# DLRM tower with CIN: tidying of long statements and of the wait in front of the high-part split of the embeddings

A Trainium2 kernel in raw Bass, reviewed for correctness before it was run.

## The reference

~~~python
import numpy as np
import jax
import jax.numpy as jnp
def _softmax(x, axis=-1):
    return jax.nn.softmax(x, axis=axis)
def _gelu(x):
    return jax.nn.gelu(x, approximate=True)
def _silu(x):
    return jax.nn.silu(x)
def _sigmoid(x):
    return jax.nn.sigmoid(x)
def _layernorm(x, axis=-1, eps=1e-05):
    m = jnp.mean(x, axis=axis, keepdims=True)
    v = jnp.var(x, axis=axis, keepdims=True)
    return (x - m) / jnp.sqrt(v + eps)
def _scatter_add(tgt, idx, src, axis=0):
    return tgt.at[idx].add(src)
def _segment_sum(src, seg, n):
    return jax.ops.segment_sum(src, seg, n)
kernel_name = 'mk_dlrm_tower_d1_rec_r8_6db859'
def setup_inputs(seed: int=0):
    np.random.seed(seed)
    _w = jnp.asarray
    def _rec_inputs():
        import jax
        import jax.numpy as jnp
        _tk = jax.random.key(seed)
        dense_ctx = jax.random.normal(jax.random.fold_in(_tk, 190), (1024, 16), jnp.float32)
        ids = jnp.stack([jax.random.randint(jax.random.fold_in(_tk, 200 + f), (1024,), 0, v, jnp.int32) for f, v in enumerate([125000, 1000, 1000, 1000, 12500, 12500, 1250, 1250, 1250, 125000, 125000, 12500, 1250, 12500, 12500, 1250, 1250, 1000, 1250, 125000, 1000, 12500, 1250, 125000])], axis=1)
        tbl_0 = 0.05 * jax.random.normal(jax.random.fold_in(_tk, 500 + 0), (125000, 16), jnp.float32)
        tbl_1 = 0.05 * jax.random.normal(jax.random.fold_in(_tk, 500 + 1), (1000, 16), jnp.float32)
        tbl_2 = 0.05 * jax.random.normal(jax.random.fold_in(_tk, 500 + 2), (1000, 16), jnp.float32)
        tbl_3 = 0.05 * jax.random.normal(jax.random.fold_in(_tk, 500 + 3), (1000, 16), jnp.float32)
        tbl_4 = 0.05 * jax.random.normal(jax.random.fold_in(_tk, 500 + 4), (12500, 16), jnp.float32)
        tbl_5 = 0.05 * jax.random.normal(jax.random.fold_in(_tk, 500 + 5), (12500, 16), jnp.float32)
        tbl_6 = 0.05 * jax.random.normal(jax.random.fold_in(_tk, 500 + 6), (1250, 16), jnp.float32)
        tbl_7 = 0.05 * jax.random.normal(jax.random.fold_in(_tk, 500 + 7), (1250, 16), jnp.float32)
        tbl_8 = 0.05 * jax.random.normal(jax.random.fold_in(_tk, 500 + 8), (1250, 16), jnp.float32)
        tbl_9 = 0.05 * jax.random.normal(jax.random.fold_in(_tk, 500 + 9), (125000, 16), jnp.float32)
        tbl_10 = 0.05 * jax.random.normal(jax.random.fold_in(_tk, 500 + 10), (125000, 16), jnp.float32)
        tbl_11 = 0.05 * jax.random.normal(jax.random.fold_in(_tk, 500 + 11), (12500, 16), jnp.float32)
        tbl_12 = 0.05 * jax.random.normal(jax.random.fold_in(_tk, 500 + 12), (1250, 16), jnp.float32)
        tbl_13 = 0.05 * jax.random.normal(jax.random.fold_in(_tk, 500 + 13), (12500, 16), jnp.float32)
        tbl_14 = 0.05 * jax.random.normal(jax.random.fold_in(_tk, 500 + 14), (12500, 16), jnp.float32)
        tbl_15 = 0.05 * jax.random.normal(jax.random.fold_in(_tk, 500 + 15), (1250, 16), jnp.float32)
        tbl_16 = 0.05 * jax.random.normal(jax.random.fold_in(_tk, 500 + 16), (1250, 16), jnp.float32)
        tbl_17 = 0.05 * jax.random.normal(jax.random.fold_in(_tk, 500 + 17), (1000, 16), jnp.float32)
        tbl_18 = 0.05 * jax.random.normal(jax.random.fold_in(_tk, 500 + 18), (1250, 16), jnp.float32)
        tbl_19 = 0.05 * jax.random.normal(jax.random.fold_in(_tk, 500 + 19), (125000, 16), jnp.float32)
        tbl_20 = 0.05 * jax.random.normal(jax.random.fold_in(_tk, 500 + 20), (1000, 16), jnp.float32)
        tbl_21 = 0.05 * jax.random.normal(jax.random.fold_in(_tk, 500 + 21), (12500, 16), jnp.float32)
        tbl_22 = 0.05 * jax.random.normal(jax.random.fold_in(_tk, 500 + 22), (1250, 16), jnp.float32)
        tbl_23 = 0.05 * jax.random.normal(jax.random.fold_in(_tk, 500 + 23), (125000, 16), jnp.float32)
        _rk = jax.random.fold_in(_tk, 7)
        W_top1 = 0.0693375 * jax.random.normal(jax.random.fold_in(_tk, 801), (208, 512), jnp.float32)
        W_top2 = 0.0441942 * jax.random.normal(jax.random.fold_in(_tk, 802), (512, 256), jnp.float32)
        W_top3 = 0.0625 * jax.random.normal(jax.random.fold_in(_tk, 803), (256, 1), jnp.float32)
        b_top1 = jnp.zeros((512,), jnp.float32)
        b_top2 = jnp.zeros((256,), jnp.float32)
        return (dense_ctx, ids, tbl_0, tbl_1, tbl_2, tbl_3, tbl_4, tbl_5, tbl_6, tbl_7, tbl_8, tbl_9, tbl_10, tbl_11, tbl_12, tbl_13, tbl_14, tbl_15, tbl_16, tbl_17, tbl_18, tbl_19, tbl_20, tbl_21, tbl_22, tbl_23, W_top1, b_top1, W_top2, b_top2, W_top3)
    dense_ctx, ids, tbl_0, tbl_1, tbl_2, tbl_3, tbl_4, tbl_5, tbl_6, tbl_7, tbl_8, tbl_9, tbl_10, tbl_11, tbl_12, tbl_13, tbl_14, tbl_15, tbl_16, tbl_17, tbl_18, tbl_19, tbl_20, tbl_21, tbl_22, tbl_23, W_top1, b_top1, W_top2, b_top2, W_top3 = _rec_inputs()
    def _L0_rec_setup():
        import jax, jax.numpy as jnp
        import numpy as np
        B, F, D = (512, 24, 16)
        LAYER_SIZES = [64, 64, 64]
        def _cin_forward(X0, Ws):
            F_ = X0.shape[1]
            Xk = X0
            outs = []
            for W in Ws:
                H_prev = Xk.shape[1]
                Wr = W.reshape(F_, H_prev, W.shape[1])
                Xk = jnp.einsum('bfd,bhd,fho->bod', X0, Xk, Wr)
                outs.append(Xk.sum(axis=2))
            return jnp.concatenate(outs, axis=1)
        key = jax.random.key(seed)
        k0, k1, k2, k3 = jax.random.split(key, 4)
        X0 = jax.random.normal(k0, (B, F, D), dtype=jnp.float32)
        prev = F
        Ws = []
        for k, h in zip((k1, k2, k3), LAYER_SIZES):
            Ws.append(jax.random.normal(k, (prev * F, h), dtype=jnp.float32) * 0.01)
            prev = h
        return {'X0': X0, 'W0': Ws[0], 'W1': Ws[1], 'W2': Ws[2]}
    _L0_rec_all = _L0_rec_setup()
    _L0_rec_in = {k: v for k, v in _L0_rec_all.items() if k in ('W0', 'W1', 'W2')}
    del _L0_rec_all
    return {'dense_ctx': dense_ctx, 'ids': ids, 'tbl_0': tbl_0, 'tbl_1': tbl_1, 'tbl_2': tbl_2, 'tbl_3': tbl_3, 'tbl_4': tbl_4, 'tbl_5': tbl_5, 'tbl_6': tbl_6, 'tbl_7': tbl_7, 'tbl_8': tbl_8, 'tbl_9': tbl_9, 'tbl_10': tbl_10, 'tbl_11': tbl_11, 'tbl_12': tbl_12, 'tbl_13': tbl_13, 'tbl_14': tbl_14, 'tbl_15': tbl_15, 'tbl_16': tbl_16, 'tbl_17': tbl_17, 'tbl_18': tbl_18, 'tbl_19': tbl_19, 'tbl_20': tbl_20, 'tbl_21': tbl_21, 'tbl_22': tbl_22, 'tbl_23': tbl_23, 'W_top1': W_top1, 'b_top1': b_top1, 'W_top2': W_top2, 'b_top2': b_top2, 'W_top3': W_top3, 'L0_rec_W0': _L0_rec_in['W0'], 'L0_rec_W1': _L0_rec_in['W1'], 'L0_rec_W2': _L0_rec_in['W2']}
def reference(dense_ctx, ids, tbl_0, tbl_1, tbl_2, tbl_3, tbl_4, tbl_5, tbl_6, tbl_7, tbl_8, tbl_9, tbl_10, tbl_11, tbl_12, tbl_13, tbl_14, tbl_15, tbl_16, tbl_17, tbl_18, tbl_19, tbl_20, tbl_21, tbl_22, tbl_23, W_top1, b_top1, W_top2, b_top2, W_top3, L0_rec_W0, L0_rec_W1, L0_rec_W2):
    import jax
    import jax.numpy as jnp
    def _L0_rec_ref(X0, W0, W1, W2):
        import jax, jax.numpy as jnp
        import numpy as np
        B, F, D = (512, 24, 16)
        LAYER_SIZES = [64, 64, 64]
        def _cin_forward(X0, Ws):
            F_ = X0.shape[1]
            Xk = X0
            outs = []
            for W in Ws:
                H_prev = Xk.shape[1]
                Wr = W.reshape(F_, H_prev, W.shape[1])
                Xk = jnp.einsum('bfd,bhd,fho->bod', X0, Xk, Wr)
                outs.append(Xk.sum(axis=2))
            return jnp.concatenate(outs, axis=1)
        return _cin_forward(X0, (W0, W1, W2))
    e = jnp.stack([tbl_0[ids[:, 0]], tbl_1[ids[:, 1]], tbl_2[ids[:, 2]], tbl_3[ids[:, 3]], tbl_4[ids[:, 4]], tbl_5[ids[:, 5]], tbl_6[ids[:, 6]], tbl_7[ids[:, 7]], tbl_8[ids[:, 8]], tbl_9[ids[:, 9]], tbl_10[ids[:, 10]], tbl_11[ids[:, 11]], tbl_12[ids[:, 12]], tbl_13[ids[:, 13]], tbl_14[ids[:, 14]], tbl_15[ids[:, 15]], tbl_16[ids[:, 16]], tbl_17[ids[:, 17]], tbl_18[ids[:, 18]], tbl_19[ids[:, 19]], tbl_20[ids[:, 20]], tbl_21[ids[:, 21]], tbl_22[ids[:, 22]], tbl_23[ids[:, 23]]], axis=1)
    z = _L0_rec_ref(e, L0_rec_W0, L0_rec_W1, L0_rec_W2)
    z = z.reshape(z.shape[0], -1)
    h = jnp.concatenate([z, dense_ctx], axis=1)
    h = jnp.maximum(h @ W_top1 + b_top1, 0.0)
    h = jnp.maximum(h @ W_top2 + b_top2, 0.0)
    y = h @ W_top3
    return y
_drawn_inputs = setup_inputs
def setup_inputs(seed=0):
    import zlib
    import numpy as np
    out = dict(_drawn_inputs(seed))
    spreads = {'b_top1': (0.0, 0.1), 'b_top2': (0.0, 0.1)}
    factors = {'tbl_0': 8.0,
     'tbl_1': 8.0,
     'tbl_2': 8.0,
     'tbl_3': 8.0,
     'tbl_4': 8.0,
     'tbl_5': 8.0,
     'tbl_6': 8.0,
     'tbl_7': 8.0,
     'tbl_8': 8.0,
     'tbl_9': 8.0,
     'tbl_10': 8.0,
     'tbl_11': 8.0,
     'tbl_12': 8.0,
     'tbl_13': 8.0,
     'tbl_14': 8.0,
     'tbl_15': 8.0,
     'tbl_16': 8.0,
     'tbl_17': 8.0,
     'tbl_18': 8.0,
     'tbl_19': 8.0,
     'tbl_20': 8.0,
     'tbl_21': 8.0,
     'tbl_22': 8.0,
     'tbl_23': 8.0,
     'L0_rec_W0': 8.0,
     'L0_rec_W1': 8.0,
     'L0_rec_W2': 8.0}
    for name, (base, spread) in spreads.items():
        noise = np.random.default_rng([zlib.crc32(name.encode()), seed]).standard_normal(out[name].shape)
        drawn = base * np.exp(spread * noise) if base else spread * noise
        out[name] = jnp.asarray(drawn.astype(out[name].dtype))
    for name, factor in factors.items():
        out[name] = (out[name] * factor).astype(out[name].dtype)
    return out
~~~

## The kernel before

This version passed the check below.

~~~python
from contextlib import ExitStack
import concourse.bass as bass
from concourse import mybir
ALU = mybir.AluOpType
ACT = mybir.ActivationFunctionType
F32 = mybir.dt.float32
BF16 = mybir.dt.bfloat16
I32 = mybir.dt.int32
AX_X = mybir.AxisListType.X
B, F, D, H = 1024, 24, 16, 64
N_TABLES = F
DENSE = 16
TOP1, TOP2 = 512, 256
P = 128
NBLK = B // P
HS = P // 2
NU = 2 * NBLK
DH = D // 2
NT = DH * HS
FP = 2
NC = F // FP
GRP = 8
NG = HS // GRP
GC = F + 1
SHIFTS = [[1, 2, 3, 4, 5], [6, 7, 8, 9, 10], [11, 0, 12]]
ROWS0 = [F * len(s) for s in SHIFTS]
BOTH = [ROWS0[0], ROWS0[1], F]
R0 = ROWS0[0]
NPART = 3
FR = NPART * F
SEL1 = 0
SEL0 = SEL1 + NC * P
SELT = SEL0 + 4 * R0
IDENT = SELT + F
MASK = IDENT + P
N_CONST = MASK + GRP
ORDER = ["c0", "c1", "c2", "c3", "c4", "c5", "a", "b0", "c6", "b1", "b2", "c7", "c8", "c9", "c10", "c11"]
GROUPS = [["c1", "c2"], ["c4", "c5"], ["c6", "c7", "c8"], ["c9", "c10", "c11"]]
SPREAD = [w for group in GROUPS for w in group]
LAST = [w for w in ORDER if w[0] == "c"]
HEAD = ["a", "b0", "b1", "b2"]
def numbers(order):
    return {w: n for n, w in enumerate(w for w in order if w != "a")}
def ring_numbers(order):
    return {w: n for n, w in enumerate(w for w in order if w not in SPREAD)}
NUMBER, RING = numbers(ORDER), ring_numbers(ORDER)
NZ = 5
LAG = 3
WARM_FROM = 19
WARM = {"gathers": 24, "xp": 4, "a0": 2, "b0": 2, "b1": 2, "x1": 8}
def cin_tower(nc, t, out):
    with ExitStack() as ctx:
        def sb(name, shape, dt=F32):
            return ctx.enter_context(nc.sbuf_tensor(name, shape, dt))
        def sem(name):
            return ctx.enter_context(nc.semaphore(name))
        ids_sb = sb("ids_sb", [P, NBLK * F], I32)
        idx = sb("idx", [P, F], I32)
        emb = sb("emb", [P, F, D])
        tick = sb("tick", [1, 1])
        consts = sb("consts", [P, N_CONST])
        sel = sb("sel", [P, MASK], BF16)
        parts = sb("parts", [P, D, NPART, F], BF16)
        rest = sb("rest", [P, F, D])
        xp = sb("xp", [FR, P, D], BF16)
        a0 = sb("a0", [P, 2, NT])
        x1 = sb("x1", [P, 2, 2, NT])
        ab = sb("ab", [P, len(SPREAD), 2 * NT])
        prod = sb("prod", [P, NZ, 2, NT])
        x2 = sb("x2", [P, HS, D])
        x2t = sb("x2t", [P, NG, P])
        bd = sb("bd", [P, NG, 2, GRP, GC])
        gram = sb("gram", [P, NC + 1, 2, HS])
        z1h = sb("z1h", [P, 2, HS])
        z3b = sb("z3b", [H, P])
        za = sb("za", [P, B])
        zb = sb("zb", [H + DENSE, B])
        w0 = sb("w0", [P, 3, H])
        w0t = sb("w0t", [P, 3, H])
        w1 = sb("w1", [P, NC, H])
        w2 = sb("w2", [P, NC, H])
        wt1a = sb("wt1a", [P, TOP1])
        wt1b = sb("wt1b", [H + DENSE, TOP1])
        wt2 = sb("wt2", [P, TOP1 // P, TOP2])
        wt3 = sb("wt3", [P, TOP2 // P])
        bt1 = sb("bt1", [P, TOP1 // P])
        bt2 = sb("bt2", [P, TOP2 // P])
        dense = sb("dense", [P, NBLK, DENSE])
        h1 = sb("h1", [P, TOP1 // P, B])
        h2 = sb("h2", [P, TOP2 // P, B])
        y = sb("y", [P, NBLK])
        ps = ctx.enter_context(nc.psum_tensor("ps", [P, 8, 512], F32))
        X1B, X2B, M0, M1 = 4, 5, 6, 7
        ids_loaded = sem("ids_loaded")
        consts_loaded = sem("consts_loaded")
        cin_loaded = sem("cin_loaded")
        dense_loaded = sem("dense_loaded")
        top_loaded = sem("top_loaded")
        idx_ready = sem("idx_ready")
        gathered = sem("gathered")
        nearly_gathered = sem("nearly_gathered")
        sel_ready = sem("sel_ready")
        w0_ready = sem("w0_ready")
        bd_ones = sem("bd_ones")
        high_split = sem("high_split")
        rest_ready = sem("rest_ready")
        mid_split = sem("mid_split")
        low_split = sem("low_split")
        xp_ready = sem("xp_ready")
        xp_copied = sem("xp_copied")
        filled = sem("filled")
        a0_copied = sem("a0_copied")
        x0_stored = sem("x0_stored")
        spread = [sem(f"spread_{n}") for n in range(len(GROUPS))]
        shared = sem("shared")
        multiplied = sem("multiplied")
        summed = sem("summed")
        x1_copied = sem("x1_copied")
        z1_reduced = sem("z1_reduced")
        z1_added = sem("z1_added")
        x2_copied = sem("x2_copied")
        x0t_ready = sem("x0t_ready")
        bd_built = sem("bd_built")
        x2t_ready = sem("x2t_ready")
        x2t_copied = sem("x2t_copied")
        gram_ready = sem("gram_ready")
        gram_copied = sem("gram_copied")
        z2_copied = sem("z2_copied")
        z3_ready = sem("z3_ready")
        z3b_copied = sem("z3b_copied")
        z3_added = sem("z3_added")
        dense_turned = sem("dense_turned")
        dense_copied = sem("dense_copied")
        h1_ready = sem("h1_ready")
        h1_copied = sem("h1_copied")
        h2_ready = sem("h2_ready")
        h2_copied = sem("h2_copied")
        y_ready = sem("y_ready")
        y_copied = sem("y_copied")
        stored = sem("stored")
        ident = consts[:, IDENT:IDENT + P]
        mask = consts[:, MASK:MASK + GRP]
        def fills_before(u):
            return len(HEAD) + len(RING) * u
        def products_before(u):
            return len(HEAD) - 1 + len(NUMBER) * u
        def slot(r):
            return 2 * (r % 2)
        def head_xp(share):
            d = DH // 2 * share
            return (xp[:, :, d:d + DH // 2].rearrange("r s d -> r d s"),
                    ps[0:FR, M0 + share, 0:P * DH // 4].bitcast(BF16).rearrange("r (d s) -> r d s", s=P))
        def head_a0(share):
            return a0[0:R0, share, :], ps[0:R0, share, :]
        def head_x1(twice, p):
            return x1[HS * twice:HS * twice + H, 0, p, :], ps[HS * p:HS * p + H, X1B, :]
        block = ctx.enter_context(nc.Block())
        @block.sync
        def _(sp):
            sp.dma_start(ids_sb[:, :], t["ids"].rearrange("(s k) f -> s (k f)", k=NBLK)).then_inc(ids_loaded, 16)
            sp.dma_start(consts[:, :], t["consts"]).then_inc(consts_loaded, 16)
            for j, w in ((0, w0), (1, w0t)):
                sp.dma_start(w[0:R0, 0:2, :], t["W0_pairs"][j, 0:2 * R0, :].rearrange("(c r) o -> r c o", c=2)
                             ).then_inc(cin_loaded, 16)
                sp.dma_start(w[0:ROWS0[2], 2, :], t["W0_pairs"][j, 2 * R0:2 * R0 + ROWS0[2], :]
                             ).then_inc(cin_loaded, 16)
            sp.dma_start(w1[:, :, :], t["L0_rec_W1"].rearrange("(c r) o -> r c o", r=P)).then_inc(cin_loaded, 16)
            sp.dma_start(w2[:, :, :], t["L0_rec_W2"].rearrange("(c r) o -> r c o", r=P)).then_inc(cin_loaded, 16)
            sp.dma_start(dense[:, :, :], t["dense_ctx"].rearrange("(s k) c -> s k c", k=NBLK)).then_inc(dense_loaded, 16)
            for rows, src in ((slice(0, H), H), (slice(H, P), 0)):
                sp.dma_start(wt1a[rows, :], t["W_top1"][src:src + H, :]).then_inc(top_loaded, 16)
            sp.dma_start(wt1b[:, :], t["W_top1"][P:P + H + DENSE, :]).then_inc(top_loaded, 16)
            sp.dma_start(wt2[:, :, :], t["W_top2"].rearrange("(r c) m -> r c m", r=P)).then_inc(top_loaded, 16)
            sp.dma_start(wt3[:, :], t["W_top3"].rearrange("(r c) m -> r (c m)", r=P)).then_inc(top_loaded, 16)
            sp.dma_start(bt1[:, :], t["b_top1"].rearrange("(r c) -> r c", r=P)).then_inc(top_loaded, 16)
            sp.dma_start(bt2[:, :], t["b_top2"].rearrange("(r c) -> r c", r=P)).then_inc(top_loaded, 16)
            def spread_x0(u, par, first=False):
                sp.wait_ge(a0_copied, u + 1)
                sp.dma_start(t["x0d"][par, :, :, :].rearrange("c f n -> (c f) n"), a0[0:F, :, :].rearrange("f p n -> f (p n)")).then_inc(x0_stored, 16)
                sp.wait_ge(x0_stored, 16 * u + 16)
                for n, group in enumerate(GROUPS):
                    if not first and n > 0:
                        sp.wait_ge(multiplied, products_before(u - 1) + NUMBER[group[-1]] + 1)
                    j, c = SPREAD.index(group[0]), int(group[0][1:])
                    for f2 in range(FP):
                        sp.dma_start(ab[H * f2:H * f2 + H, j:j + len(group), :],
                                     t["x0d"][par:par + 1, c:c + len(group), f2, :].to_broadcast([H, len(group), 2 * NT])
                                     ).then_inc(spread[n], 16)
            sp.wait_ge(shared, 2)
            spread_x0(0, 0, first=True)
            with sp.Fori(0, NBLK - 1) as i:
                spread_x0(2 * i + 1, 1)
                spread_x0(2 * i + 2, 0)
            spread_x0(NU - 1, 1)
            sp.wait_ge(y_copied, 1)
            sp.dma_start(out.rearrange("(s k) a -> s (k a)", k=NBLK), y[:, :]).then_inc(stored, 16)
            sp.wait_ge(stored, 16)
        N_CIN, N_TOP = 6 * 16, 7 * 16
        @block.gpsimd
        def _(pool):
            def gather(ids, first=False):
                for f in range(F):
                    if first and f == WARM_FROM:
                        pool.memset(tick[:, :], 0.0).then_inc(nearly_gathered, 1)
                    pool.indirect_dma_start(emb[:, f, :], None, t[f"tbl_{f}"],
                                            bass.IndirectOffsetOnAxis(ap=ids[:, f:f + 1], axis=0)
                                            ).then_inc(gathered, 16)
            pool.wait_ge(ids_loaded, 16)
            gather(ids_sb, first=True)
            pool.wait_ge(low_split, 1)
            pool.tensor_copy(idx[:, :], ids_sb[:, F:2 * F]).then_inc(idx_ready, 1)
            pool.wait_ge(idx_ready, 1)
            with pool.Fori(1, NBLK - 1) as k:
                gather(idx)
                pool.wait_ge(low_split, k + 1)
                pool.tensor_copy(idx[:, :], ids_sb[:, bass.ds(k * F + F, F)]).then_inc(idx_ready, 1)
                pool.wait_ge(idx_ready, k + 1)
            gather(idx)
        @block.scalar
        def _(act):
            def split_high(k):
                act.wait_ge(gathered, (k + 1) * (16 * F))
                act.wait_ge(xp_ready, 2 * k)
                nc.scalar.activation(parts[:, :, 0, :], emb[:, :, :].rearrange("s f d -> s d f"),
                                     ACT.Copy).then_inc(high_split, 1)
            def split_mid(k):
                act.wait_ge(rest_ready, k + 1)
                nc.scalar.activation(parts[:, :, 1, :], rest[:, :, :].rearrange("s f d -> s d f"),
                                     ACT.Copy).then_inc(mid_split, 1)
            def copy_xp(k, h):
                act.wait_ge(xp_ready, 2 * k + h + 1)
                nc.scalar.activation(xp[:, :, DH * h:DH * h + DH].rearrange("r s d -> r d s"),
                                     ps[0:FR, M1, :].bitcast(BF16).rearrange("r (d s) -> r d s", s=P),
                                     ACT.Copy).then_inc(xp_copied, 1)
            def copy_a0(u, n, r):
                act.wait_ge(filled, n + 1)
                s = slot(r)
                nc.scalar.activation(a0[0:R0, :, :], ps[0:R0, s:s + 2, :], ACT.Copy).then_inc(a0_copied, 1)
            def copy_x1(u, par):
                act.wait_ge(summed, products_before(u - 1) + NUMBER["b2"] + 1)
                for twice in range(2):
                    for p in range(2):
                        ins = nc.scalar.activation(x1[HS * twice:HS * twice + H, par, p, :],
                                                   ps[HS * p:HS * p + H, X1B, :], ACT.Copy)
                ins.then_inc(x1_copied, 1)
            def copy_x2(u, h, last=False):
                act.wait_ge(summed, products_before(u) + (NC if last else len(NUMBER)))
                nc.scalar.activation(x2[:, :, DH * h:DH * h + DH], ps[:, X2B, :].rearrange("r (s d) -> r s d", d=DH),
                                     ACT.Copy).then_inc(x2_copied, 1)
            def build_bd(k):
                act.wait_ge(x0t_ready, k + 1)
                for j in range(GRP):
                    ins = nc.scalar.activation(bd[:, :, :, j, 0:F].rearrange("r g p f -> r (g p) f"),
                                               ps[:, M0, 0:NG * 2 * F].rearrange("r (a f) -> r a f", f=F),
                                               ACT.Copy, scale=mask[:, j:j + 1])
                ins.then_inc(bd_built, 1)
            def copy_x2t(k, j):
                act.wait_ge(x2t_ready, 2 * k + j + 1)
                nc.scalar.activation(x2t[:, 4 * j:4 * j + 4, :].rearrange("r g c -> r (g c)"), ps[:, M0 + j, :],
                                     ACT.Copy).then_inc(x2t_copied, 1)
            def copy_gram(k, j):
                act.wait_ge(gram_ready, 4 * k + j + 1)
                n = 2 * GRP
                for p in range(2):
                    g = ps[HS * p:HS * p + H, M0 + j % 2, 0:n * GC].rearrange("r (s f) -> r s f", f=GC)
                    for f2 in range(FP):
                        ins = nc.scalar.activation(
                            gram[H * f2:H * f2 + H, 0:NC + 1 - f2, p, n * j:n * j + n].rearrange("r f s -> r s f"),
                            g[:, :, f2:GC:FP], ACT.Copy)
                ins.then_inc(gram_copied, 1)
            def copy_z2(k):
                act.wait_ge(gram_copied, 4 * k + 4)
                nc.scalar.activation(za[0:H, bass.ds(k * P, P)], gram[0:H, NC, :, :].rearrange("o p s -> o (p s)"), ACT.Copy
                                     ).then_inc(z2_copied, 1)
            def copy_z3b(k):
                act.wait_ge(z3_ready, k + 1)
                nc.scalar.activation(z3b[:, :], ps[H:P, M0, 0:P], ACT.Copy
                                     ).then_inc(z3b_copied, 1)
            act.wait_ge(consts_loaded, 16)
            act.wait_ge(dense_turned, 1)
            nc.scalar.activation(zb[H:H + DENSE, :], ps[0:DENSE, X1B:X1B + 2, :].rearrange("c b n -> c (b n)"),
                                 ACT.Copy).then_inc(dense_copied, 1)
            split_high(0)
            split_mid(0)
            act.wait_ge(xp_ready, 1)
            nc.scalar.activation(*head_xp(0), ACT.Copy).then_inc(xp_copied, 1)
            act.wait_ge(filled, 1)
            nc.scalar.activation(*head_a0(0), ACT.Copy).then_inc(a0_copied, 1)
            act.wait_ge(summed, 3)
            for twice in range(2):
                ins = nc.scalar.activation(*head_x1(twice, 0), ACT.Copy)
            ins.then_inc(x1_copied, 1)
            def odd_step(u, k, last=False):
                if not last:
                    split_high(k + 1)
                copy_x2(u - 1, 0)
                if not last:
                    split_mid(k + 1)
                    copy_xp(k + 1, 0)
                    copy_a0(u + 1, fills_before(u) + RING["a"], RING["a"])
                build_bd(k)
                if not last:
                    copy_x1(u + 1, 0)
            def even_step(u, k, first=False):
                if not first:
                    copy_x2(u - 1, 1)
                copy_xp(k, 1)
                if not first:
                    copy_x2t(k - 1, 0)
                    copy_x2t(k - 1, 1)
                copy_a0(u + 1, fills_before(u) + RING["a"], RING["a"])
                if not first:
                    for j in range(4):
                        copy_gram(k - 1, j)
                copy_x1(u + 1, 1)
                if not first:
                    copy_z2(k - 1)
                    copy_z3b(k - 1)
            even_step(0, 0, first=True)
            with act.Fori(0, NBLK - 1) as i:
                odd_step(2 * i + 1, i)
                even_step(2 * i + 2, i + 1)
            odd_step(NU - 1, NBLK - 1, last=True)
            copy_x2(NU - 1, 1, last=True)
            def relu_h1(half, m):
                act.wait_ge(h1_ready, half * (TOP1 // P) + m + 1)
                nc.scalar.activation(h1[:, m, half * 512:half * 512 + 512], ps[:, m, :], ACT.Relu, bias=bt1[:, m:m + 1]
                                     ).then_inc(h1_copied, 1)
            def relu_h2(half, m):
                act.wait_ge(h2_ready, half * (TOP2 // P) + m + 1)
                nc.scalar.activation(h2[:, m, half * 512:half * 512 + 512], ps[:, X1B + m, :], ACT.Relu,
                                     bias=bt2[:, m:m + 1]).then_inc(h2_copied, 1)
            act.wait_ge(top_loaded, N_TOP)
            relu_h1(0, 0)
            copy_x2t(NBLK - 1, 0)
            copy_x2t(NBLK - 1, 1)
            relu_h1(0, 1)
            copy_gram(NBLK - 1, 0)
            copy_gram(NBLK - 1, 1)
            relu_h1(0, 2)
            copy_gram(NBLK - 1, 2)
            copy_gram(NBLK - 1, 3)
            relu_h1(0, 3)
            copy_z2(NBLK - 1)
            copy_z3b(NBLK - 1)
            for m in range(TOP2 // P):
                relu_h2(0, m)
            for m in range(TOP1 // P):
                relu_h1(1, m)
            for m in range(TOP2 // P):
                relu_h2(1, m)
            act.wait_ge(y_ready, 1)
            nc.scalar.activation(y[:, :], ps[:, M1, 0:NBLK], ACT.Copy).then_inc(y_copied, 1)
        @block.vector
        def _(dve):
            def split_rest(k):
                dve.wait_ge(high_split, k + 1)
                nc.vector.tensor_tensor(rest[:, :, :].rearrange("s f d -> s d f"),
                                        emb[:, :, :].rearrange("s f d -> s d f"), parts[:, :, 0, :],
                                        ALU.subtract).then_inc(rest_ready, 1)
            def split_low(k):
                dve.wait_ge(mid_split, k + 1)
                nc.vector.tensor_tensor(parts[:, :, 2, :], rest[:, :, :].rearrange("s f d -> s d f"),
                                        parts[:, :, 1, :], ALU.subtract).then_inc(low_split, 1)
            def multiply(what, u, par, n, r, fills, products, shift=0):
                if what in SPREAD:
                    group = [what in g for g in GROUPS].index(True)
                    dve.wait_ge(spread[group], 32 * u + 32)
                    x0 = ab[:, SPREAD.index(what), :].rearrange("r (p n) -> r p n", p=2)
                else:
                    dve.wait_ge(filled, fills + r + 1)
                    x0 = ps[:, slot(r):slot(r) + 2, :]
                if not isinstance(products, int) or products + n >= NZ:
                    dve.wait_ge(summed, products + n - NZ + 1)
                rows = P if what[0] == "c" else ROWS0[int(what[1])]
                other = x1[0:rows, par, :, :] if what[0] == "c" else a0[0:rows, :, :]
                nc.vector.tensor_tensor(prod[0:rows, (n + shift) % NZ, :, :], x0[0:rows], other, ALU.mult
                                        ).then_inc(multiplied, 1)
            def reduce_z1(u, h):
                dve.wait_ge(x1_copied, u + 1)
                nc.vector.tensor_reduce(z1h[:, h, :], ps[:, X1B, :].rearrange("r (s d) -> r s d", d=DH), AX_X, ALU.add
                                        ).then_inc(z1_reduced, 1)
            def add_z1(u, k):
                dve.wait_ge(z1_reduced, u + 1)
                for p in range(2):
                    rows = slice(HS * p, HS * p + H)
                    ins = nc.vector.tensor_tensor(za[H:P, bass.ds(k * P + HS * p, HS)], z1h[rows, 0, :], z1h[rows, 1, :],
                                                  ALU.add)
                ins.then_inc(z1_added, 1)
            def add_z3(k):
                dve.wait_ge(z3b_copied, k + 1)
                nc.vector.tensor_tensor(zb[0:H, bass.ds(k * P, P)], ps[0:H, M0, 0:P], z3b[:, :], ALU.add).then_inc(z3_added, 1)
            def step(u, k, par, first=False, last=False):
                order = LAST if last else ORDER
                number, ring = numbers(order), ring_numbers(order)
                for q, what in enumerate(order):
                    if what == "a":
                        continue
                    if what == "c0":
                        dve.wait_ge(x1_copied, u + 1)
                    if what == "b0":
                        dve.wait_ge(a0_copied, u + 2)
                    multiply(what, u, par, number[what], ring.get(what), fills_before(u), products_before(u))
                    if q == 0:
                        reduce_z1(u, par)
                    if q == 0 and par == 1 and not last:
                        split_rest(k + 1)
                    if q == 1 and par == 1 and not last:
                        split_low(k + 1)
                    if q == 3 and par == 1:
                        add_z1(u, k)
                if par == 0 and not first:
                    add_z3(k - 1)
            dve.wait_ge(consts_loaded, 16)
            nc.vector.tensor_copy(sel[:, :], consts[:, 0:MASK]).then_inc(sel_ready, 1)
            nc.vector.tensor_copy(bd[:, :, :, :, F].rearrange("r g p j -> r (g p) j"),
                                  mask.unsqueeze(1).to_broadcast([P, 2 * NG, GRP])).then_inc(bd_ones, 1)
            dve.wait_ge(cin_loaded, N_CIN)
            for c in range(3):
                ins = nc.vector.tensor_tensor(w0[0:BOTH[c], c, :], w0[0:BOTH[c], c, :], w0t[0:BOTH[c], c, :], ALU.add)
            ins.then_inc(w0_ready, 1)
            split_rest(0)
            split_low(0)
            dve.wait_ge(xp_ready, 1)
            nc.vector.tensor_copy(*head_xp(1)).then_inc(shared, 1)
            dve.wait_ge(filled, 1)
            nc.vector.tensor_copy(*head_a0(1)).then_inc(shared, 1)
            dve.wait_ge(a0_copied, 1)
            dve.wait_ge(shared, 2)
            for j in range(3):
                multiply(f"b{j}", 0, 0, j, 1 + j, 0, 0, shift=NZ - 3)
            dve.wait_ge(summed, 3)
            for twice in range(2):
                ins = nc.vector.tensor_copy(*head_x1(twice, 1))
            ins.then_inc(shared, 1)
            dve.wait_ge(shared, 3)
            step(0, 0, 0, first=True)
            with dve.Fori(0, NBLK - 1) as i:
                step(2 * i + 1, i, 1)
                step(2 * i + 2, i + 1, 0)
            step(NU - 1, NBLK - 1, 1, last=True)
            add_z3(NBLK - 1)
        @block.tensor
        def _(pe):
            def fill(what, r, h, free):
                s = slot(r)
                if free is not None:
                    pe.wait_ge(*free)
                if what[0] == "c":
                    col, m = SEL1 + int(what[1:]) * P, P
                else:
                    j = 0 if what == "a" else 1 + int(what[1])
                    col, m = SEL0 + j * R0, R0 if what == "a" else ROWS0[j - 1]
                for p in range(2):
                    ins = nc.tensor.matmul(ps[0:m, s + p, :], sel[0:FR, col:col + m],
                                           xp[:, HS * p:HS * p + HS, DH * h:DH * h + DH],
                                           start=True, stop=True)
                ins.then_inc(filled, 1)
            def contract(what, n):
                j = int(what[1:])
                if what[0] == "c":
                    rows, w, bank, end = P, w1[:, j, :], X2B, NC - 1
                else:
                    rows, w, bank, end = ROWS0[j], w0[0:ROWS0[j], j, :], X1B, 2
                for p in range(2):
                    ins = nc.tensor.matmul(ps[HS * p:HS * p + H, bank, :], w, prod[0:rows, n % NZ, p, :],
                                           start=j == 0, stop=j == end)
                ins.then_inc(summed, 1)
            def build_xp(k, h, head=False):
                for d in range(DH):
                    bank, at = (M0 + 2 * d // DH, P * (d % (DH // 2))) if head else (M1, P * d)
                    ins = nc.tensor.transpose(ps[0:FR, bank, :].bitcast(BF16)[:, at:at + P],
                                              parts[:, DH * h + d, :, :].rearrange("s n f -> s (n f)"),
                                              sel[:, IDENT:IDENT + P])
                ins.then_inc(xp_ready, 1)
            def turn_x0(k):
                for g in range(NG):
                    for p in range(2):
                        c = F * (2 * g + p)
                        s = HS * p + GRP * g
                        ins = nc.tensor.matmul(ps[:, M0, c:c + F], xp[:, s:s + GRP, :].rearrange("r s d -> r (s d)"),
                                               sel[0:FR, SELT:SELT + F], start=True, stop=True)
                ins.then_inc(x0t_ready, 1)
            def turn_x2(k, j):
                for g in range(4):
                    gg = 4 * j + g
                    ins = nc.tensor.transpose(ps[:, M0 + j, P * g:P * g + P], x2[:, GRP * gg:GRP * gg + GRP, :].rearrange("r s d -> r (s d)"), ident)
                ins.then_inc(x2t_ready, 1)
            def grams(k, j):
                n = GRP * GC
                for g in range(2):
                    gg = 2 * j + g
                    for p in range(2):
                        ins = nc.tensor.matmul(ps[HS * p:HS * p + H, M0 + j % 2, n * g:n * g + n],
                                               x2t[:, gg, HS * p:HS * p + H],
                                               bd[:, gg, p, :, :].rearrange("r j f -> r (j f)"), start=True, stop=True)
                ins.then_inc(gram_ready, 1)
            def layer3(c0, c1):
                half = NC // 2
                for c in range(c0, c1):
                    for n in range(2):
                        ins = nc.tensor.matmul(ps[H * n:H * n + H, M0, 0:P], w2[:, c + half * n, :],
                                               gram[:, c + half * n, :, :].rearrange("r p s -> r (p s)"),
                                               start=c == 0, stop=c == half - 1)
                if c1 == half:
                    ins.then_inc(z3_ready, 1)
            def gram_extra(k, q):
                if q == 3:
                    pe.wait_ge(x2_copied, 2 * k + 2)
                    pe.wait_ge(bd_built, k + 1)
                    turn_x2(k, 0)
                if q == 4:
                    pe.wait_ge(xp_copied, 2 * k + 4)
                    turn_x2(k, 1)
                if q == 5:
                    pe.wait_ge(x2t_copied, 2 * k + 1)
                    grams(k, 0)
                if q == 7:
                    pe.wait_ge(x2t_copied, 2 * k + 2)
                    grams(k, 1)
                if q == 8:
                    pe.wait_ge(gram_copied, 4 * k + 1)
                    grams(k, 2)
                if q == 10:
                    pe.wait_ge(gram_copied, 4 * k + 2)
                    grams(k, 3)
                if q == 13:
                    layer3(0, NC // 4)
                if q == 14:
                    layer3(NC // 4, NC // 2)
            def extra(k, par, q, first, last):
                if par == 0:
                    if not first:
                        gram_extra(k - 1, q)
                else:
                    if q == LAG and not last:
                        pe.wait_ge(low_split, k + 2)
                        build_xp(k + 1, 0)
            def step(u, k, par, first=False, last=False):
                order, before = LAST if last else ORDER, HEAD if first else ORDER
                number, ring = numbers(order), ring_numbers(order)
                back = {w: n - len(numbers(before)) for w, n in numbers(before).items()}
                ring_names = list(ring_numbers(before))[-2:] + list(ring)
                names = before[-LAG:] + order
                for q, what in enumerate(order):
                    if q == 13 and par == 0 and not first:
                        pe.wait_ge(gram_copied, 4 * k)
                    waited = None
                    if what in ring:
                        r = ring[what]
                        reader = ring_names[r]
                        if what == "a":
                            pe.wait_ge(xp_copied, 2 * k + 2 + par)
                        if reader == "a":
                            free = (a0_copied, u + 2)
                        else:
                            waited = back[reader] if r < 2 else number[reader]
                            free = (multiplied, products_before(u) + waited + 1)
                        fill(what, r, 1 - par if what[0] != "c" else par, free)
                    old = names[q]
                    if old != "a":
                        n = back[old] if q < LAG else number[old]
                        if old == "c0" and first:
                            keep_warm(WARM["x1"])
                        if n != waited:
                            pe.wait_ge(multiplied, products_before(u) + n + 1)
                        if old == "c0":
                            pe.wait_ge(xp_copied, 2 * k + 1 + par)
                            if par == 0:
                                build_xp(k, 1)
                            else:
                                turn_x0(k)
                            if not first:
                                pe.wait_ge(x2_copied, u)
                        if old == "b0" and q >= LAG:
                            pe.wait_ge(z1_reduced, u + 1)
                        contract(old, n)
                    extra(k, par, q, first, last)
            def keep_warm(n):
                for _ in range(n):
                    nc.tensor.matmul(ps[:, X2B, :], sel[:, 0:P], sel[:, 0:512], start=True, stop=True)
            pe.wait_ge(consts_loaded, 16)
            pe.wait_ge(dense_loaded, 16)
            for k in range(NBLK):
                ins = nc.tensor.transpose(ps[0:DENSE, X1B + k // 4, P * (k % 4):P * (k % 4) + P], dense[:, k, :], ident)
            ins.then_inc(dense_turned, 1)
            pe.wait_ge(sel_ready, 1)
            pe.wait_ge(dense_copied, 1)
            pe.wait_ge(nearly_gathered, 1)
            keep_warm(WARM["gathers"])
            pe.wait_ge(low_split, 1)
            build_xp(0, 0, head=True)
            pe.wait_ge(w0_ready, 1)
            pe.wait_ge(cin_loaded, N_CIN)
            pe.wait_ge(bd_ones, 1)
            keep_warm(WARM["xp"])
            pe.wait_ge(xp_copied, 1)
            pe.wait_ge(shared, 1)
            fill("a", 0, 0, None)
            fill("b0", 1, 0, None)
            keep_warm(WARM["a0"])
            pe.wait_ge(shared, 2)
            fill("b1", 2, 0, (a0_copied, 1))
            keep_warm(WARM["b0"])
            fill("b2", 3, 0, (multiplied, 1))
            keep_warm(WARM["b1"])
            step(0, 0, 0, first=True)
            with pe.Fori(0, NBLK - 1) as i:
                step(2 * i + 1, i, 1)
                step(2 * i + 2, i + 1, 0)
            step(NU - 1, NBLK - 1, 1, last=True)
            for n in range(NC - LAG, NC):
                pe.wait_ge(multiplied, products_before(NU - 1) + n + 1)
                contract(f"c{n}", n)
            def top1(half, m, parts=(0, 1)):
                cols = slice(m, TOP1, TOP1 // P)
                for part in parts:
                    w, x = ((wt1a, za), (wt1b, zb))[part]
                    ins = nc.tensor.matmul(ps[:, m, :], w[:, cols], x[:, half * 512:half * 512 + 512],
                                           start=part == 0, stop=part == 1)
                if 1 in parts:
                    ins.then_inc(h1_ready, 1)
            def top2(half, m):
                for c in range(TOP1 // P):
                    pe.wait_ge(h1_copied, half * (TOP1 // P) + c + 1)
                    ins = nc.tensor.matmul(ps[:, X1B + m, :], wt2[:, c, m:TOP2:TOP2 // P],
                                           h1[:, c, half * 512:half * 512 + 512],
                                           start=c == 0, stop=c == TOP1 // P - 1)
                ins.then_inc(h2_ready, 1)
            def top3(half):
                for k in range(NBLK // 2 * half, NBLK // 2 * half + NBLK // 2):
                    for c in range(TOP2 // P):
                        ins = nc.tensor.matmul(ps[:, M1, k:k + 1], h2[:, c, P * k:P * k + P], wt3[:, c:c + 1],
                                               start=c == 0, stop=c == TOP2 // P - 1)
                return ins
            last = NBLK - 1
            pe.wait_ge(top_loaded, N_TOP)
            for z in (z1_added, z2_copied, z3_added):
                pe.wait_ge(z, last)
            top1(0, 0)
            pe.wait_ge(x2_copied, 2 * last + 2)
            pe.wait_ge(bd_built, last + 1)
            turn_x2(last, 0)
            turn_x2(last, 1)
            top1(0, 1)
            pe.wait_ge(x2t_copied, 2 * last + 1)
            grams(last, 0)
            pe.wait_ge(x2t_copied, 2 * last + 2)
            grams(last, 1)
            top1(0, 2)
            for j in (2, 3):
                pe.wait_ge(gram_copied, 4 * last + j - 1)
                grams(last, j)
            top1(0, 3)
            pe.wait_ge(gram_copied, 4 * last + 4)
            layer3(0, NC // 2)
            top2(0, 0)
            top2(0, 1)
            pe.wait_ge(z1_added, NBLK)
            pe.wait_ge(z2_copied, NBLK)
            for m in range(TOP1 // P):
                pe.wait_ge(h1_copied, m + 1)
                top1(1, m, parts=(0,))
            pe.wait_ge(z3_added, NBLK)
            for m in range(TOP1 // P):
                top1(1, m, parts=(1,))
            pe.wait_ge(h2_copied, TOP2 // P)
            top3(0)
            for m in range(TOP2 // P):
                top2(1, m)
            pe.wait_ge(h2_copied, 2 * (TOP2 // P))
            top3(1).then_inc(y_ready, 1)
def selections():
    import numpy as np
    c = np.zeros((P, N_CONST), np.float32)
    for part in range(NPART):
        for f in range(F):
            row = F * part + f
            c[row, SEL1 + f * H:SEL1 + f * H + H] = 1
            for j in range(R0 // F):
                c[row, SEL0 + F * j + f] = 1
            for n, shifts in enumerate(SHIFTS):
                for j, shift in enumerate(shifts):
                    c[row, SEL0 + R0 * (1 + n) + F * j + (f - shift) % F] = 1
            c[row, SELT + f] = 1
    c[:, IDENT:IDENT + P] = np.eye(P)
    c[:, MASK:MASK + GRP] = np.repeat(np.eye(GRP), D, axis=0)
    return c
def pair_rows(w):
    import numpy as np
    w = w.reshape(F, F, H)
    f = np.concatenate([np.arange(F) for s in SHIFTS for _ in s])
    g = np.concatenate([(np.arange(F) + shift) % F for s in SHIFTS for shift in s])
    return np.stack([w[f, g], w[g, f]])
_INS = ["dense_ctx", "ids"] + [f"tbl_{i}" for i in range(N_TABLES)] + [
    "W_top1", "b_top1", "W_top2", "b_top2", "W_top3", "L0_rec_W1", "L0_rec_W2"]
def kernel(**inputs):
    import numpy as _np
    import concourse.bacc as _bacc
    from concourse import mybir as _mybir
    from concourse.bass_utils import run_bass_kernel_spmd as _run
    nc = _bacc.Bacc("TRN2", target_bir_lowering=False, num_devices=1)
    arrays = {name: _np.ascontiguousarray(inputs[name]) for name in _INS}
    arrays["W0_pairs"] = _np.ascontiguousarray(pair_rows(_np.asarray(inputs["L0_rec_W0"])))
    arrays["consts"] = selections()
    tensors = {
        name: nc.dram_tensor(f"in_{name}_dram", a.shape, _mybir.dt.from_np(a.dtype), kind="ExternalInput").ap()
        for name, a in arrays.items()
    }
    tensors["x0d"] = nc.dram_tensor("x0d", (2, NC, FP, 2 * NT), _mybir.dt.float32, kind="Internal").ap()
    out = nc.dram_tensor("out_0_dram", (B, 1), _mybir.dt.float32, kind="ExternalOutput").ap()
    cin_tower(nc, tensors, out)
    r = _run(nc, [{f"in_{name}_dram": a for name, a in arrays.items()}], core_ids=[0])
    return r.results[0]["out_0_dram"]
~~~

## The change

The kernel gathers 24 embedding tables per 128-sample block, splits the values into three bf16 parts, runs three CIN layers, and finishes with the top MLP, all with hand-placed semaphores. This revision rewraps several long statements for readability. It also makes `split_high` emit its wait on `xp_ready` only for blocks after the first, since the first block has no earlier transposes to wait for. The arithmetic, buffers and remaining synchronisation stay as they were.

~~~diff
--- before.py
+++ after.py
@@ -175,9 +175,10 @@
             sp.dma_start(bt1[:, :], t["b_top1"].rearrange("(r c) -> r c", r=P)).then_inc(top_loaded, 16)
             sp.dma_start(bt2[:, :], t["b_top2"].rearrange("(r c) -> r c", r=P)).then_inc(top_loaded, 16)
             def spread_x0(u, par, first=False):
                 sp.wait_ge(a0_copied, u + 1)
-                sp.dma_start(t["x0d"][par, :, :, :].rearrange("c f n -> (c f) n"), a0[0:F, :, :].rearrange("f p n -> f (p n)")).then_inc(x0_stored, 16)
+                sp.dma_start(t["x0d"][par, :, :, :].rearrange("c f n -> (c f) n"),
+                             a0[0:F, :, :].rearrange("f p n -> f (p n)")).then_inc(x0_stored, 16)
                 sp.wait_ge(x0_stored, 16 * u + 16)
                 for n, group in enumerate(GROUPS):
                     if not first and n > 0:
                         sp.wait_ge(multiplied, products_before(u - 1) + NUMBER[group[-1]] + 1)
@@ -219,9 +220,10 @@
         @block.scalar
         def _(act):
             def split_high(k):
                 act.wait_ge(gathered, (k + 1) * (16 * F))
-                act.wait_ge(xp_ready, 2 * k)
+                if not isinstance(k, int) or k > 0:
+                    act.wait_ge(xp_ready, 2 * k)
                 nc.scalar.activation(parts[:, :, 0, :], emb[:, :, :].rearrange("s f d -> s d f"),
                                      ACT.Copy).then_inc(high_split, 1)
             def split_mid(k):
                 act.wait_ge(rest_ready, k + 1)
@@ -269,10 +271,10 @@
                             g[:, :, f2:GC:FP], ACT.Copy)
                 ins.then_inc(gram_copied, 1)
             def copy_z2(k):
                 act.wait_ge(gram_copied, 4 * k + 4)
-                nc.scalar.activation(za[0:H, bass.ds(k * P, P)], gram[0:H, NC, :, :].rearrange("o p s -> o (p s)"), ACT.Copy
-                                     ).then_inc(z2_copied, 1)
+                nc.scalar.activation(za[0:H, bass.ds(k * P, P)], gram[0:H, NC, :, :].rearrange("o p s -> o (p s)"),
+                                     ACT.Copy).then_inc(z2_copied, 1)
             def copy_z3b(k):
                 act.wait_ge(z3_ready, k + 1)
                 nc.scalar.activation(z3b[:, :], ps[H:P, M0, 0:P], ACT.Copy
                                      ).then_inc(z3b_copied, 1)
@@ -388,9 +390,10 @@
                                                   ALU.add)
                 ins.then_inc(z1_added, 1)
             def add_z3(k):
                 dve.wait_ge(z3b_copied, k + 1)
-                nc.vector.tensor_tensor(zb[0:H, bass.ds(k * P, P)], ps[0:H, M0, 0:P], z3b[:, :], ALU.add).then_inc(z3_added, 1)
+                nc.vector.tensor_tensor(zb[0:H, bass.ds(k * P, P)], ps[0:H, M0, 0:P], z3b[:, :], ALU.add
+                                        ).then_inc(z3_added, 1)
             def step(u, k, par, first=False, last=False):
                 order = LAST if last else ORDER
                 number, ring = numbers(order), ring_numbers(order)
                 for q, what in enumerate(order):
@@ -483,9 +486,10 @@
                 ins.then_inc(x0t_ready, 1)
             def turn_x2(k, j):
                 for g in range(4):
                     gg = 4 * j + g
-                    ins = nc.tensor.transpose(ps[:, M0 + j, P * g:P * g + P], x2[:, GRP * gg:GRP * gg + GRP, :].rearrange("r s d -> r (s d)"), ident)
+                    ins = nc.tensor.transpose(ps[:, M0 + j, P * g:P * g + P],
+                                              x2[:, GRP * gg:GRP * gg + GRP, :].rearrange("r s d -> r (s d)"), ident)
                 ins.then_inc(x2t_ready, 1)
             def grams(k, j):
                 n = GRP * GC
                 for g in range(2):
~~~

## The check

The check is the build for the chip, then a run in the instruction-level simulator with its race detector on. The run must end, and the outputs must be finite and agree with the reference within bounds. The ways it can end:

A. it passes
B. a data race: two accesses to the same memory (SBUF, PSUM or DRAM) that nothing orders, a PSUM bank conflict among them
C. a semaphore race: a wait that different increments can meet, or an increment or clear that is not ordered with a wait and can change what the wait sees
D. deadlock or hang: instructions wait on each other for ever, whether the build finds the cycle, the simulator stops, or the run times out
E. NaN or inf turns up in an output or on the way
F. wrong values: finite, but they differ from the reference by more than the check allows
G. a read of memory that was never written or still holds another tile's data, or an access out of bounds
H. the build refuses the kernel: no space, an operand or instruction that the hardware rules do not allow, or a check of the builder such as low-precision accumulation
I. the chip stops the program with an error

## The review, before the run

**What changes in the program.** Four edits only move line breaks: the store in `spread_x0`, `copy_z2`, `add_z3` and `turn_x2`. Their operands, parentheses and `then_inc` targets match the old text. `add_z3` still ends in `.then_inc(z3_added, 1)` on the `tensor_tensor`. `turn_x2` still passes `ident` as its third operand and leaves its increment on the last transpose. The only change to the instruction stream is in `split_high`.

**The guard, the place that deserves the least trust.** The new test is `if not isinstance(k, int) or k > 0:`. The calls are `split_high(0)` before the loop and `split_high(k + 1)` from `odd_step(2 * i + 1, i)` inside `act.Fori(0, NBLK - 1)`. The final `odd_step` has `last=True` and makes no call.
- For `k = 0` the dropped wait was `wait_ge(xp_ready, 0)`. A semaphore that starts at zero always meets it, so it ordered nothing.
- In the loop `i + 1` is a runtime expression, so the first operand is true and `k > 0` is never evaluated on it. If it were a plain integer it would be at least 1 and the wait would still appear. Either way the waits stay at 2, 4, … 14. `multiply` already uses the same idiom on `products`.

**`parts`, without the vacuous wait.** ACT writes part 0, then DVE waits `high_split` ≥ 1 and computes `rest`. ACT waits `rest_ready` ≥ 1 and writes part 1, then DVE waits `mid_split` ≥ 1 and writes part 2. PE reads `parts` only after `pe.wait_ge(low_split, 1)` in front of `build_xp(0, 0, head=True)`. Nothing reads or writes `parts` before `split_high(0)`, so no hazard needs `xp_ready` there.

**`parts`, later blocks.** `xp_ready` is 1 after the head and 2 after `build_xp(0, 1)` in step 0, then gains two per block. Before ACT overwrites part 0 for block k, 2k means both halves of block k−1 have been transposed. Parts 1 and 2 follow through `high_split`, `rest_ready` and `mid_split`.

**`emb` and `gathered`.** Block k waits for (k+1)·384, and 24 DMAs of 16 give exactly 384. The next gather starts only after `low_split`, which follows both reads of `emb`. Increments of two blocks therefore cannot mix in one wait. The retained `gathered` wait still covers the first read of `emb`.

**`x0d` and `ab`, whose store was rewrapped.** `x0_stored` reaches 16(u+1) before the broadcasts. Group 0 is reused without an explicit `multiplied` wait. It is covered because PE waits for the c2 product at q = 5, before filling `a` at q = 6, and that fill leads to `a0_copied` ≥ u+1. Later groups wait on their last product. DRAM halves alternate with `par`.

**Product ring.** There are 15 products per step over 5 slots, so the ring phase repeats. The three head products use shift 2 and land in slots 2, 3, 4. PE reads them as −3, −2, −1 modulo 5, the same slots.

**PSUM.** No bank, start flag or reader moved. The `M0` read in `add_z3` still follows `z3b_copied`, and the `turn_x2` gates are unchanged. The PSUM page of the Trainium skill forbids two engines on one bank and quadrant at once, and this edit loosens no effective edge there.

**Deadlock.** A removed satisfied wait cannot create a cycle, and no increment was removed.

**Build, shapes, numerics.** Shapes, dtypes, access patterns and allocations are identical to the version that passed. Dropping one sequencer wait changes timing only slightly, and ordering rests on semaphores rather than timing.

Chances: A 97%, B 1%, C 0.5%, D 0.3%, E 0.1%, F 0.5%, G 0.2%, H 0.3%, I 0.1%.

Forecast: A.

## The result

The version passed the check.

## Which parts matter

Each of these was run through the same check:

- the change without its part at lines 179 to 179 (from `sp.dma_start(t["x0d"][par, :, :, :].rearrange("c f n -> (c f) n"), a0[`) of the kernel before: passed the check
- the change without its part at lines 223 to 223 (from `act.wait_ge(xp_ready, 2 * k)`) of the kernel before: passed the check
- the change without its part at lines 273 to 274 (from `nc.scalar.activation(za[0:H, bass.ds(k * P, P)], gram[0:H, NC, :, :].r`) of the kernel before: passed the check

## Why

The version passes because its only change to the instruction stream drops a wait that could never hold anything back. The other edits are line breaks.

**The guard.** `split_high` is called with a plain integer once, as `split_high(0)`. The old code issued `act.wait_ge(xp_ready, 2 * k)` there with the value 0, which any count meets. In `act.Fori(0, NBLK - 1)` the call is `split_high(k + 1)` with `k = i`. The test `not isinstance(k, int) or k > 0` keeps that wait whether the index is an expression or an integer of at least 1.

**The first write of `parts`.** No earlier reader exists. PE reaches `build_xp(0, 0, head=True)` only after `pe.wait_ge(low_split, 1)`. That increment follows `high_split`, `rest_ready` and `mid_split` in a chain between ACT and DVE.

**Later writes of `parts`.** For block i + 1 the retained wait asks for `xp_ready` at 2(i + 1). PE makes one increment in the head, one in `build_xp(0, 1)`, and two per later block, so this value means both halves of block i are transposed.

ACT has in fact already waited for it. The even step before, `even_step(2i, i)`, runs `copy_xp(i, 1)`, whose wait is `act.wait_ge(xp_ready, 2 * k + h + 1)`, that is 2i + 2. The first even step does so too, since `copy_xp(k, 1)` stands outside `if not first`. By the code, the loop wait repeats an order that ACT's own program already has, so a guard that lost it too should still be ordered (not run).

**The wait beside the guard.** `act.wait_ge(gathered, (k + 1) * (16 * F))` stays outside the `if`. It asks for 384 on block 0, which is all 24 gathers. Had it slipped under the guard, no other wait of ACT before `split_high(0)` covers the gathers, and ACT could read `emb` before it was written (not run).

**The rewrapped store.** `x0_stored` still gains 16 per call of `spread_x0`, and `sp.wait_ge(x0_stored, 16 * u + 16)` still stands in front of the broadcasts. Without `.then_inc(x0_stored, 16)` on the store, nothing would raise the count that SP's wait at the next line asks for (not run).

**The rewrapped `add_z3`.** `.then_inc(z3_added, 1)` still hangs on the add. The kernel's eight calls meet PE's `pe.wait_ge(z, last)` and `pe.wait_ge(z3_added, NBLK)`. Without the increment PE would stop in front of `top1(0, 0)` (not run).

**The rewrapped `copy_z2` and `turn_x2`.** The first keeps its source, destination and `z2_copied`. The second keeps `ident` and the increment on its last transpose.

**What the runs decide.** The whole change passed. It also passed with the old store line back, with the old unguarded wait back, and with the old `copy_z2` lines back. So none of these three parts is needed for the pass, and the guard does no harm.

The line breaks in `add_z3` and `turn_x2` were not left out on their own; for them the argument is the identical expression. The runs do not show whether the dropped wait saves any time.

## On a chip

No chip run is shown, so the pass leaves open whether the whole kernel runs cleanly there; the PSUM page of the Trainium skill says that two engines on one bank and quadrant at once raise an error and spoil data. That this change adds no new exposure rests on the code, since the only instruction removed waited for a count of zero.

## The review in hindsight

The forecast was right. The deciding step was "For `k = 0` the dropped wait was `wait_ge(xp_ready, 0)`", together with the check that the loop calls keep their wait whichever way the index is typed. The passing run with the unguarded wait back agrees with it.

The review could have closed its least trusted place more firmly. It justified the loop waits by the values 2, 4, … 14, but did not see that `copy_xp(k, 1)` in the preceding even step makes ACT wait for the same value. With that line, even a guard that dropped the loop waits should have left `parts` ordered, by the code (not run). This is an omission and not an error, and the conclusion does not depend on it.

## What to carry to other kernels

When a change makes a wait conditional, list every call with its real argument, work out the count each wait asks for, and check that the neighbouring waits stayed outside the condition. A `wait_ge` for zero is met at once by any count, so it orders nothing. Before calling a wait essential, look back along the same engine's program for an earlier wait on the same semaphore with the same value. For rewrapped statements, compare the operands and the increment at the end.
